# A change to a kernel

A Trainium2 kernel in raw Bass. Each change is traced through the code before it is run; then its result is given, and at the end why.

## The inputs

The reference program's inputs, by name, type and shape:

~~~text
x: float32 [16, 128, 256]
ctx_1024: float32 [16, 128, 256]
L0_xattn_wq: float32 [256, 256]
L0_xattn_bq: float32 [256]
L0_xattn_wk: float32 [256, 256]
L0_xattn_bk: float32 [256]
L0_xattn_wv: float32 [256, 256]
L0_xattn_bv: float32 [256]
L0_ffn_Wg: float32 [256, 8]
L0_ffn_bg: float32 [8]
L0_ffn_W1: float32 [8, 256, 1024]
L0_ffn_b1: float32 [8, 1024]
L0_ffn_W2: float32 [8, 1024, 256]
L0_ffn_b2: float32 [8, 256]
~~~

## The kernel

This version passes the check below. Parts that the changes do not touch are left out, as marked.

~~~python
from contextlib import ExitStack
import concourse.bass as bass
from concourse import mybir
P = 128
ALU = mybir.AluOpType
ACT = mybir.ActivationFunctionType
AX_X = mybir.AxisListType.X
F32 = mybir.dt.float32
F32R = mybir.dt.float32r
F16 = mybir.dt.float16
BF16 = mybir.dt.bfloat16
I32 = mybir.dt.int32
def build_xattn_moe(nc, x, ctx_in, wq, bq, wk, bk, wv, bv, wg, bg, w1, b1, w2, b2, out):
    NB, S, D = x.shape
    NE, _, F = w1.shape
    HEADS = 16
    HD = D // HEADS
    DC = D // P
    FC = F // P
    HC = HEADS // DC
    GH = 4
    NG = HEADS // GH
    VW = 32
    U = 4
    NU = NB // U
    N = NB * S
    TPE = N // P
    ITEM = 2 * P
    ROW = D + NE
    SKIP = 2 * N
    SCALE = 1.0 / HD ** 0.5
    TOPK = 2
# ... lines 33 to 38 left out
    table = nc.dram_tensor("token_table", [N, ROW], F32).ap()
    table_v = table.rearrange("(b s) d -> b s d", s=S)
    with ExitStack() as stack:
        def sb(name, shape, dt=F32):
            return stack.enter_context(nc.sbuf_tensor(name, shape, dt))
        def sem(name):
            return stack.enter_context(nc.semaphore(name))
        ident = sb("ident", [P, P])
        head_mask = sb("head_mask", [P, HC])
        earlier = sb("earlier", [P, P], BF16)
        ones_bf = sb("ones_bf", [P, P], BF16)
        iota_s = sb("iota_s", [P, P])
        iota_c = sb("iota_c", [P, P])
        codes = sb("codes", [P, U, NE])
# ... lines 53 to 55 left out
        tok1 = sb("tok1", [P, NB])
# ... lines 57 to 64 left out
        NBR = NE * FC + 2 * DC
# ... lines 66 to 89 left out
        rstd2 = sb("rstd2", [P, 1])
        xn2 = sb("xn2", [P, D])
        xn2T = sb("xn2T", [P, DC, P])
        lg = sb("lg", [P, U, NE])
        lgs = sb("lgs", [P, U, NE])
        ex = sb("ex", [P, U, NE])
        pr = sb("pr", [P, U, NE])
        pr2 = sb("pr2", [P, U, NE])
        eq = sb("eq", [P, U, NE])
        t4 = sb("t4", [P, 4, U])
        top = sb("top", [P, TOPK, U])
        code = sb("code", [P, TOPK, U])
        onehot = sb("onehot", [P, TOPK, U, NE])
        ohr = sb("ohr", [P, TOPK, U, NE])
        ohw = sb("ohw", [P, TOPK, U, NE])
        wtop = sb("wtop", [P, TOPK, U])
        cw = sb("cw", [P, U, NE])
        picked = sb("picked", [P, U, NE], BF16)
        before = sb("before", [P, U, NE], BF16)
        run = sb("run", [P, NE], BF16)
        rank = sb("rank", [P, TOPK, U])
        rank_i = sb("rank_i", [P, TOPK, U], I32)
        tile_i = sb("tile_i", [P, TOPK, U], I32)
        slot_i = sb("slot_i", [P, TOPK, U], I32)
        slot_f = sb("slot_f", [P, TOPK, U])
        col_f = sb("col_f", [P, TOPK, U])
        hot_s = sb("hot_s", [P, TOPK * U, P], F16)
        hot_c = sb("hot_c", [P, TOPK * U, P], F16)
        ids = sb("ids", [P, NE * TPE])
        ids_f = sb("ids_f", [P, NE * TPE])
        ids_get = sb("ids_get", [P, NE * TPE], I32)
        ids_put = sb("ids_put", [P, NE * TPE], I32)
        cnt_f = sb("cnt_f", [P, NE])
# ... lines 123 to 150 left out
        ps = stack.enter_context(nc.psum_tensor("ps", [P, 8, 512], F32))
        PT, OB, MB = 4, 6, 7
        RK = D
# ... lines 154 to 190 left out
        lg_read = sem("logits_read")
        lg_s = sem("logits_shifted")
        ex_s = sem("router_exp_done")
        cw_s = sem("combine_weights_done")
        cw_out = sem("combine_weights_stored")
        pick_s = sem("choices_done")
        rank_read = sem("ranks_read")
        rank_ps = sem("ranks_in_psum")
        hot_s_done = sem("onehots_done")
        ids_ps = sem("ids_in_psum")
        ids_s = sem("ids_added")
        run_s = sem("totals_done")
        cnt_ps = sem("counts_in_psum")
# ... lines 204 to 226 left out
        def wait_alone(eng, signal, value):
            if not isinstance(value, int):
                if eng.engine not in wait_registers:
                    wait_registers[eng.engine] = eng.alloc_register(f"wait_value_{len(wait_registers)}")
                eng.reg_mov(wait_registers[eng.engine], value)
                value = wait_registers[eng.engine]
            eng.wait_ge(consts, 1)
            eng.wait_ge(signal, value)
        def groups(eng, body):
            body(0, False)
            with eng.Fori(1, NU - 1) as q:
                body(q, False)
            body(NU - 1, True)
        @block.sync
        def _(sp):
            sp.dma_start(x_all[:, 0:U, :], x_v[:, 0:U, :]).then_inc(x_in[0], 16)
            sp.dma_start(ctx_sb[:], ctx_in[0]).then_inc(ctx_s, 16)
            sp.dma_start(x_all[:, U:, :], x_v[:, U:, :]).then_inc(x_in[1], 16)
            for b in range(2):
                sp.wait_ge(xcT_ps, b + 1)
                sp.dma_start(ctx_sb[:], ctx_in[b + 1]).then_inc(ctx_s, 16)
            def store_cw(q):
                sp.wait_ge(cw_s, q + 1)
                sp.dma_start(table_v[bass.ds(q * U, U), :, D:ROW].rearrange("b s e -> s b e"),
                             cw[:]).then_inc(cw_out, 16)
            def body(q, last):
                for u in range(U):
                    b = q * U + u
                    sp.wait_ge(x1_s, b + 1)
                    sp.dma_start(out_v[bass.ds(b, 1)].rearrange("o s d -> (o s) d"), x1[:]).then_inc(x1_out, 16)
                    sp.wait_ge(xn2_s, b + 1)
                    sp.dma_start(table_v[bass.ds(b, 1), :, 0:D].rearrange("o s d -> (o s) d"),
                                 xn2[:]).then_inc(xn2_out, 16)
                    if not (last and u >= U - 3):
                        sp.wait_ge(xcT_ps, b + 3)
                        sp.dma_start(ctx_sb[:], ctx_in[bass.ds(b + 3, 1)].rearrange("o s d -> (o s) d")
                                     ).then_inc(ctx_s, 16)
                    if u == 3 and not (isinstance(q, int) and q == 0):
                        store_cw(q - 1)
            groups(sp, body)
            store_cw(NU - 1)
            sp.wait_ge(x1_out, NB * 16)
            sp.wait_ge(xn2_out, NB * 16)
            sp.wait_ge(cw_out, NU * 16)
            with sp.Fori(0, NE // 2 - 1) as pair:
                for par in range(2):
                    sp.wait_ge(lo1_done, pair * 2 + (par + 1))
                    sp.wait_ge(lo2_done, pair * 2 + (par + 1))
                    e = pair * 2 + (par + 2)
                    sp.dma_start(w1_raw[par][:], w1_v[bass.ds(e, 1)].rearrange("o p c f -> (o p) c f")
                                 ).then_inc(w_in[par], 16)
                    sp.dma_start(w2_raw[par][:], w2_v[bass.ds(e, 1)].rearrange("o p c d -> (o p) c d")
                                 ).then_inc(w_in[par], 16)
            sp.wait_ge(lists, 1)
            done = sp.alloc_register("sp_items_done")
            sp.reg_mov(done, 0)
            for e in range(NE):
                n = sp.value_load(items[0:1, e:e + 1], min_val=2, max_val=N // ITEM)
                sp.reg_add(done, done, n)
            total = sp.snap(done)
            wait_alone(sp, put_s, (total + 3) * 32)
        @block.tensor
        def _(pe):
            def rank_group(q):
                pe.wait_ge(pick_s, q + 1)
                rk = ps[:, MB, RK:RK + U * NE]
                pe.matmul(rk, earlier[:], picked[:].rearrange("p u e -> p (u e)"), start=True, stop=False)
                pe.matmul(rk, ones_bf[:], before[:].rearrange("p u e -> p (u e)"), start=False, stop=True
                          ).then_inc(rank_ps, 1)
            def place_ids(q):
                pe.wait_ge(hot_s_done, q + 1)
                for k in range(TOPK * U):
                    m = pe.matmul(ps[:, MB, 384:512], hot_s[:, k, :], hot_c[:, k, :],
                                  start=(k == 0), stop=(k == TOPK * U - 1))
                m.then_inc(ids_ps, 1)
            def prep(b):
                pe.wait_ge(consts, 1)
                pe.wait_ge(xn_done, b + 1)
                pe.wait_ge(ctx_s, (b + 1) * 16)
                if isinstance(b, int) and b == 0:
                    pass
                else:
                    pe.wait_ge(v_sb, b)
                for j in range(2 * DC):
                    src = xn if j < DC else ctx_sb
                    m = pe.transpose(ps[:, MB, j * P:(j + 1) * P], src[:, (j % DC) * P:(j % DC + 1) * P], ident[:])
                m.then_inc(xcT_ps, 1)
                pe.wait_ge(xcT_sb, b + 1)
                if isinstance(b, int) and b == 0:
                    pe.wait_ge(wts_in, 64)
                for j in range(2 * DC):
                    w = wq_sb if j < DC else wk_sb
                    src = 0 if j < DC else DC
                    for c in range(DC):
                        m = pe.matmul(ps[:, OB, j * P:(j + 1) * P], w[:, c, (j % DC) * P:(j % DC + 1) * P],
                                      xcT[:, src + c, :], start=(c == 0), stop=(c == DC - 1))
                m.then_inc(qk_ps, 1)
                for c in range(DC):
                    m = pe.matmul(ps[:, MB, 0:D], xcT[:, DC + c, :], wv_sb[:, c, :],
                                  start=(c == 0), stop=(c == DC - 1))
                m.then_inc(v_ps, 1)
            def scores(b):
                pe.wait_ge(qk_sb, b + 1)
                for c in range(DC):
                    pe.wait_ge(kmask_s, b * DC + c + 1)
                    for g in range(HC // GH):
                        m = pe.matmul(ps[:, c * (HC // GH) + g, :], qkT[:, c, :],
                                      kmask[:, c, g * GH:(g + 1) * GH, :], start=True, stop=True)
                    m.then_inc(s_ps, 1)
            def turn_probs(b, g):
                pe.wait_ge(exp_s, b * NG + g + 1)
                if g >= 2:
                    pe.wait_ge(pT_act if g % 2 else pT_dve, b * (NG // 2) + g // 2)
                elif g == 1 and not (isinstance(b, int) and b == 0):
                    pe.wait_ge(lg_read, b)
                for i in range(GH):
                    m = pe.transpose(ps[:, PT + g % 2, i * P:(i + 1) * P], probs[:, g * GH + i, :], ident[:])
                m.then_inc(pT_ps, 1)
            def times_v(b, g, more1):
                pe.wait_ge(pT_act if g % 2 else pT_dve, b * (NG // 2) + g // 2 + 1)
                if g == 0:
                    pe.wait_ge(v_sb, b + 1)
# ... lines 349 to 355 left out
            def body(q, last):
                for u in range(U):
                    b = q * U + u
                    more1 = not (last and u >= U - 1)
                    more2 = not (last and u >= U - 2)
                    turn_probs(b, 0)
                    turn_probs(b, 1)
                    for g in range(NG):
                        times_v(b, g, more1)
                        if g + 2 < NG:
                            turn_probs(b, g + 2)
                    if more1:
                        scores(b + 1)
                    pe.wait_ge(o_sb, b + 1)
                    for g in range(NG):
                        m = pe.transpose(ps[:, PT, g * P:(g + 1) * P], oT_sb[:, g, :], ident[:])
                    m.then_inc(o_ps, 1)
                    if more2:
                        if u == 2 and not (isinstance(q, int) and q == 0):
                            pe.wait_ge(rank_read, q)
                        if u == 3 and not (isinstance(q, int) and q == 0):
                            pe.wait_ge(ids_s, q)
                        prep(b + 2)
                    pe.wait_ge(xn2_s, b + 1)
                    for c in range(DC):
                        m = pe.transpose(ps[:, PT + 1, c * P:(c + 1) * P], xn2[:, c * P:(c + 1) * P], ident[:])
                    m.then_inc(xn2T_ps, 1)
                    pe.wait_ge(xn2T_sb, b + 1)
                    for c in range(DC):
                        m = pe.matmul(ps[:, PT + 1, D + u * NE:D + (u + 1) * NE], xn2T[:, c, :], wg_sb[:, c, :],
                                      start=(c == 0), stop=(c == DC - 1))
                    m.then_inc(lg_ps, 1)
                    if u == 1 and not (isinstance(q, int) and q == 0):
                        rank_group(q - 1)
                    if u == 2 and not (isinstance(q, int) and q == 0):
                        place_ids(q - 1)
            pe.wait_ge(consts, 1)
            pe.wait_ge(small_in, 48)
            pe.transpose(ps[:, PT, 0:NBR], bias_rows[:], ident[0:NBR, 0:NBR]).then_inc(bias_ps, 1)
            prep(0)
            scores(0)
            prep(1)
            groups(pe, body)
            rank_group(NU - 1)
            place_ids(NU - 1)
            pe.wait_ge(run_s, 1)
            pe.matmul(ps[:, PT + 1, 0:NE], ones_bf[:], run[:], start=True, stop=True).then_inc(cnt_ps, 1)
            g = pe.alloc_register("pe_item")
            pe.reg_mov(g, 1)
            chunks = pe.alloc_register("pe_chunks")
            pe.reg_mov(chunks, 0)
            pairs = pe.alloc_register("pe_pairs")
            pe.reg_mov(pairs, 0)
# ... lines 409 to 456 left out
        def _(act):
# ... lines 458 to 470 left out
            def copy_xcT(b):
                act.wait_ge(xcT_ps, b + 1)
                act.copy(xcT[:], ps[:, MB, :].rearrange("p (j n) -> p j n", j=2 * DC)).then_inc(xcT_sb, 1)
            def router_exp(q):
                act.wait_ge(lg_s, q + 1)
                act.activation(ex[:], lgs[:], ACT.Exp).then_inc(ex_s, 1)
            def exp_probs(b, chunks=range(DC)):
                for c in chunks:
# ... lines 479 to 484 left out
            def body(q, last):
                for u in range(U):
                    b = q * U + u
                    for g in (1, 3):
                        act.wait_ge(pT_ps, b * NG + g + 1)
                        if g == 3:
                            act.wait_ge(pv_s, b * NG + 2)
                        act.copy(pT[:, 1, :, :], ps[:, PT + 1, :].rearrange("p (i n) -> p i n", i=GH)
                                 ).then_inc(pT_act, 1)
                    act.wait_ge(pv_s, (b + 1) * NG)
                    act.copy(oT_sb[:], ps[:, OB, :].rearrange("p (g n) -> p g n", g=NG)).then_inc(o_sb, 1)
                    if not (last and u >= U - 1):
                        exp_probs(b + 1, [0])
                    if not (last and u >= U - 2):
                        copy_xcT(b + 2)
                    if not (last and u >= U - 1):
                        exp_probs(b + 1, range(1, DC))
                    act.wait_ge(xn2T_ps, b + 1)
                    act.copy(xn2T[:], ps[:, PT + 1, 0:D].rearrange("p (c n) -> p c n", c=DC)).then_inc(xn2T_sb, 1)
                    if u == 0 and not (isinstance(q, int) and q == 0):
                        router_exp(q - 1)
# ... lines 506 to 512 left out
            def round_weights(par, loads):
                act.wait_ge(w_in[par], loads)
                act.copy(w1_hi[par][:], w1_raw[par][:])
                act.copy(w2_hi[par][:], w2_raw[par][:]).then_inc(hi_done, 1)
# ... lines 517 to 526 left out
            def expert(e, pair, par, last):
                n = act.value_load(more_items[0:1, bass.ds(e, 1)], min_val=1, max_val=N // ITEM - 1)
                act.copy(bias_now[par][:], bias_cols[:, bass.ds(e * FC, FC)]).then_inc(bias_s, 1)
                act.wait_ge(bias_s, e + 1)
                gelu_item(par)
                if not last:
                    round_weights(1 - par, (pair + par + 1) * 32)
                with act.Fori(0, n) as _i:
                    gelu_item(par)
# ... lines 536 to 539 left out
            with act.Fori(0, NE // 2 - 1) as pair:
                for par in range(2):
                    expert(pair * 2 + par, pair, par, False)
            for par in range(2):
                expert(NE - 2 + par, NE // 2 - 1, par, par == 1)
        @block.vector
        def _(dve):
            PER_GROUP = 2 * U + 1 + 4 * U + 31
            step = [0]
            base = [0]
            def did(m):
                step[0] += 1
                m.then_inc(dve_step, 1)
            def settle(own=False):
                if own:
                    wait_alone(dve, dve_step, base[0] + step[0])
                else:
                    dve.wait_ge(dve_step, base[0] + step[0])
            def ln1_stats(q):
                for u in range(U):
                    did(dve.bn_stats(stats[:, u, :],
                                     x_all[:, bass.ds(q * U + u, 1), :].rearrange("p o d -> p (o d)")))
                settle(own=True)
                for u in range(U):
                    did(dve.bn_aggr(mv[:, u, :], stats[:, u, :]))
                settle()
                did(dve.tensor_copy(mean[:, bass.ds(q * U, U)], mv[:, :, 0:1].rearrange("p b o -> p (b o)")))
                dve.tensor_scalar(vare[:, bass.ds(q * U, U)], mv[:, :, 1:2].rearrange("p b o -> p (b o)"),
                                  1e-5, None, ALU.add).then_inc(stats_done, 1)
            def normalise(b, q):
                dve.wait_ge(rstd_done, q + 1)
# ... lines 571 to 574 left out
                dve.tensor_scalar(xn[:], x_all[:, bass.ds(b, 1), :].rearrange("p o d -> p (o d)"),
                                  mean[:, bass.ds(b, 1)], rstd[:, bass.ds(b, 1)],
                                  ALU.subtract, ALU.mult).then_inc(xn_done, 1)
            def copy_qk(b):
                dve.wait_ge(qk_ps, b + 1)
                if not (isinstance(b, int) and b == 0):
                    dve.wait_ge(s_ps, b * DC)
                    dve.wait_ge(kmask_s, b * DC)
                dve.tensor_tensor(qkT[:], ps[:, OB, :].rearrange("p (j n) -> p j n", j=2 * DC),
                                  bias_cols[:, NE * FC:NBR].unsqueeze(2).to_broadcast([P, 2 * DC, P]),
                                  ALU.add).then_inc(qk_sb, 1)
            def copy_v(b):
                dve.wait_ge(v_ps, b + 1)
                if not (isinstance(b, int) and b == 0):
                    dve.wait_ge(pv_s, b * NG)
                dve.tensor_tensor(v_ext[:, :, 0:HD], ps[:, MB, 0:D].rearrange("p (h n) -> p h n", h=HEADS),
                                  bv_bc[:].rearrange("p (h n) -> p h n", h=HEADS), ALU.add).then_inc(v_sb, 1)
            def row_max(b, c):
                dve.wait_ge(s_ps, b * DC + c + 1)
                if c == 0 and not (isinstance(b, int) and b == 0):
                    dve.wait_ge(exp_s, b * NG)
                nb = HC // GH
                dve.tensor_reduce(negmax[:, c * HC:(c + 1) * HC],
                                  ps[:, c * nb:(c + 1) * nb, :].rearrange("p g (h n) -> p (g h) n", h=GH),
                                  AX_X, ALU.max, negate=True).then_inc(max_s, 1)
            def body(q, last):
                step[0] = 0
                base[0] = first_steps + (q * PER_GROUP if isinstance(q, int) and q == 0 else q * PER_GROUP - 31)
                if not last:
                    dve.wait_ge(x_in[1], 16)
                    ln1_stats(q + 1)
                for u in range(U):
                    b = q * U + u
                    more1 = not (last and u >= U - 1)
                    more2 = not (last and u >= U - 2)
                    if more2:
                        normalise(b + 2, q if u < U - 2 else q + 1)
                    for g in (0, 2):
                        dve.wait_ge(pT_ps, b * NG + g + 1)
                        if g == 2:
                            dve.wait_ge(pv_s, b * NG + 1)
                        dve.tensor_copy(pT[:, 0, :, :], ps[:, PT, :].rearrange("p (i n) -> p i n", i=GH)
                                        ).then_inc(pT_dve, 1)
                    if not (isinstance(q, int) and q == 0):
                        (no_route, no_route, route_ranks, route_add)[u](q - 1)
                    if more1:
                        copy_v(b + 1)
                        for c in range(DC):
                            row_max(b + 1, c)
                    dve.wait_ge(o_ps, b + 1)
                    o_v = ps[:, PT, :].rearrange("p (h w) -> p h w", w=VW)
                    did(dve.reciprocal(inv_sum[:], o_v[:, :, HD:HD + 1].rearrange("p h o -> p (h o)")))
                    settle()
                    did(dve.tensor_tensor(att[:].rearrange("p (h n) -> p h n", h=HEADS), o_v[:, :, 0:HD],
                                          inv_sum[:].unsqueeze(2).to_broadcast([P, HEADS, HD]), ALU.mult))
                    settle()
                    if not (isinstance(q, int) and q == 0 and u == 0):
                        dve.wait_ge(x1_out, b * 16)
                    dve.tensor_tensor(x1[:], att[:], x_all[:, bass.ds(b, 1), :].rearrange("p o d -> p (o d)"),
                                      ALU.add).then_inc(x1_s, 1)
                    dve.wait_ge(x1_s, b + 1)
                    did(dve.bn_stats(stats2[:], x1[:]))
                    settle(own=True)
                    did(dve.bn_aggr(mv2[:], stats2[:]))
                    settle()
                    dve.tensor_scalar(vare2[:], mv2[:, 1:2], 1e-5, None, ALU.add).then_inc(var2_s, 1)
                    dve.wait_ge(rstd2_s, b + 1)
                    if not (isinstance(q, int) and q == 0 and u == 0):
                        dve.wait_ge(xn2_out, b * 16)
                    dve.tensor_scalar(xn2[:], x1[:], mv2[:, 0:1], rstd2[:], ALU.subtract, ALU.mult).then_inc(xn2_s, 1)
                    if more2:
                        copy_qk(b + 2)
                    if not (isinstance(q, int) and q == 0):
                        (route_softmax, route_choose, route_place, no_route)[u](q - 1)
                    dve.wait_ge(lg_ps, b + 1)
                    dve.tensor_tensor(lg[:, u, :], ps[:, PT + 1, D + u * NE:D + (u + 1) * NE], bg_bc[:], ALU.add
                                      ).then_inc(lg_read, 1)
            def bc(ap):
                return ap.unsqueeze(2).to_broadcast([P, U, NE])
            def no_route(q):
                pass
            def route_softmax(q):
                dve.wait_ge(lg_read, (q + 1) * U)
                did(dve.tensor_reduce(t4[:, 0, :], lg[:], AX_X, ALU.max))
                settle()
                dve.tensor_tensor(lgs[:], lg[:], bc(t4[:, 0, :]), ALU.subtract).then_inc(lg_s, 1)
                dve.wait_ge(lg_s, q + 1)
            def route_choose(q):
                dve.wait_ge(ex_s, q + 1)
                did(dve.tensor_reduce(t4[:, 1, :], ex[:], AX_X, ALU.add))
                settle()
                did(dve.reciprocal(t4[:, 2, :], t4[:, 1, :]))
                settle()
                did(dve.tensor_tensor(pr[:], ex[:], bc(t4[:, 2, :]), ALU.mult))
                settle()
                src = pr
                for k in range(TOPK):
                    did(dve.tensor_reduce(top[:, k, :], src[:], AX_X, ALU.max))
                    settle()
                    did(dve.tensor_tensor(eq[:], src[:], bc(top[:, k, :]), ALU.is_equal))
                    settle()
                    did(dve.tensor_tensor(eq[:], eq[:], codes[:], ALU.mult))
                    settle()
                    did(dve.tensor_reduce(code[:, k, :], eq[:], AX_X, ALU.max))
                    settle()
                    did(dve.tensor_tensor(onehot[:, k], codes[:], bc(code[:, k, :]), ALU.is_equal))
                    settle()
                    if k == 0:
                        did(dve.scalar_tensor_tensor(pr2[:], onehot[:, 0], -2.0, pr[:], ALU.mult, ALU.add))
                        settle()
                        src = pr2
                if not (isinstance(q, int) and q == 0):
                    dve.wait_ge(rank_ps, q)
                did(dve.tensor_tensor(picked[:], onehot[:, 0], onehot[:, 1], ALU.add))
                did(dve.tensor_copy(before[:, 0, :], run[:]))
                settle()
                for u in range(1, U):
                    did(dve.tensor_tensor(before[:, u, :], before[:, u - 1, :], picked[:, u - 1, :], ALU.add))
                    settle()
                dve.tensor_tensor(run[:], before[:, U - 1, :], picked[:, U - 1, :], ALU.add).then_inc(pick_s, 1)
            def route_ranks(q):
                dve.wait_ge(rank_ps, q + 1)
                rk = ps[:, MB, RK:RK + U * NE].rearrange("p (u e) -> p u e", u=U)
                for k in range(TOPK):
                    m = dve.tensor_tensor(ohr[:, k], onehot[:, k], rk, ALU.mult)
                m.then_inc(rank_read, 1)
                dve.wait_ge(rank_read, q + 1)
            def route_place(q):
                did(dve.tensor_tensor(t4[:, 3, :], top[:, 0, :], top[:, 1, :], ALU.add))
                settle()
                did(dve.tensor_scalar(t4[:, 3, :], t4[:, 3, :], 1e-8, None, ALU.add))
                settle()
                did(dve.reciprocal(t4[:, 2, :], t4[:, 3, :]))
                settle()
                did(dve.tensor_tensor(wtop[:], top[:], t4[:, 2:3, :].to_broadcast([P, TOPK, U]), ALU.mult))
                settle()
                did(dve.tensor_tensor(ohw[:].rearrange("p k u e -> p (k u) e"),
                                      onehot[:].rearrange("p k u e -> p (k u) e"),
                                      wtop[:].rearrange("p k u -> p (k u)").unsqueeze(2).to_broadcast([P, TOPK * U, NE]),
                                      ALU.mult))
                settle()
                if not (isinstance(q, int) and q == 0):
                    dve.wait_ge(cw_out, q * 16)
                dve.tensor_tensor(cw[:], ohw[:, 0], ohw[:, 1], ALU.add).then_inc(cw_s, 1)
                did(dve.tensor_reduce(rank[:], ohr[:], AX_X, ALU.add))
                settle()
                did(dve.tensor_copy(rank_i[:], rank[:]))
                settle()
                did(dve.tensor_scalar(tile_i[:], rank_i[:], 7, None, ALU.arith_shift_right))
                did(dve.tensor_scalar(slot_i[:], rank_i[:], P - 1, None, ALU.bitwise_and))
                settle()
                did(dve.tensor_copy(slot_f[:], slot_i[:]))
                did(dve.scalar_tensor_tensor(col_f[:], code[:], -float(TPE), tile_i[:], ALU.mult, ALU.add))
                settle()
                for k in range(TOPK):
                    for u in range(U):
                        dve.tensor_scalar(hot_s[:, k * U + u, :], iota_s[:], slot_f[:, k, u:u + 1], None, ALU.is_equal)
                        m = dve.tensor_scalar(hot_c[:, k * U + u, :], iota_c[:], col_f[:, k, u:u + 1],
                                              tok1[:, bass.ds(q * U + u, 1)], ALU.is_equal, ALU.mult)
                m.then_inc(hot_s_done, 1)
            def route_add(q):
                dve.wait_ge(ids_ps, q + 1)
                dve.tensor_tensor(ids[:], ids[:], ps[:, MB, 384:512], ALU.add).then_inc(ids_s, 1)
            did(dve.memset(v_ext[:], 0.0))
            did(dve.memset(ids[:], 0.0))
            did(dve.memset(run[:], 0.0))
            settle()
            did(dve.memset(v_ext[:, :, HD:HD + 1], 1.0))
            dve.wait_ge(x_in[0], 16)
            ln1_stats(0)
            dve.wait_ge(bias_ps, 1)
            did(dve.tensor_copy(bias_cols[:], ps[:, PT, 0:NBR]))
            dve.wait_ge(bcast_in, 48)
            dve.wait_ge(consts, 1)
# ... lines 749 to 755 left out
            copy_qk(1)
            first_steps = step[0]
            counts = []
            def counted(q, last):
                body(q, last)
                counts.append(step[0])
            groups(dve, counted)
            assert counts[1] == PER_GROUP, counts
            for part in (route_softmax, route_choose, route_ranks, route_place, route_add):
                part(NU - 1)
            dve.wait_ge(ids_s, NU)
            dve.wait_ge(pick_s, NU)
            dve.tensor_copy(cnt_f[:], run[:]).then_inc(run_s, 1)
            dve.wait_ge(cnt_ps, 1)
            dve.wait_ge(run_s, 1)
            did(dve.tensor_scalar(cnt_f[:], ps[:, PT + 1, 0:NE], float(ITEM - 1), None, ALU.add))
            settle()
            did(dve.tensor_copy(cnt_i[:], cnt_f[:]))
            settle()
            did(dve.tensor_scalar(cnt_i[:], cnt_i[:], ITEM.bit_length() - 1, None, ALU.arith_shift_right))
            settle()
            did(dve.tensor_scalar(items[:], cnt_i[:], 2.0, None, ALU.max))
# ... lines 778 to 788 left out
            def take_item(k):
# ... lines 790 to 794 left out
                dve.wait_ge(xt_hi, k)
                dve.tensor_tensor(xT_lo[:], turned, xT_hi[:].bitcast(F32), ALU.subtract).then_inc(xt_sb, 1)
            dve.wait_ge(lists, 1)
            dve.memset(cw_next[:], 0.0).then_inc(xt_sb, 1)
# ... lines 799 to 831 left out
            def expert(e, par):
                n = dve.value_load(items[0:1, bass.ds(e, 1)], min_val=2, max_val=N // ITEM)
                if par is not None:
                    dve.wait_ge(hi_done, e + 1)
                    dve.tensor_tensor(w2_lo[par][:], w2_raw[par][:], w2_hi[par][:].bitcast(F32), ALU.subtract
                                      ).then_inc(lo2_done, 1)
                with dve.Fori(0, n) as _i:
                    item(e)
# ... lines 840 to 845 left out
        def _(pool):
            n = [0]
            def did(m):
                n[0] += 1
                m.then_inc(pool_step, 1)
            def settle():
                pool.wait_ge(pool_step, n[0])
# ... lines 853 to 875 left out
            def ln1_rstd(q):
                pool.wait_ge(stats_done, q + 1)
                pool.tensor_tensor(rstd[:, bass.ds(q * U, U)], vare[:, bass.ds(q * U, U)], minus_half[:, 0:U], ALU.pow
                                   ).then_inc(rstd_done, 1)
            def mask_keys(b):
                pool.wait_ge(qk_sb, b + 1)
                for c in range(DC):
                    pool.tensor_tensor(kmask[:, c, :, :], qkT[:, DC + c:DC + c + 1, :].to_broadcast([P, HC, P]),
                                       head_mask[:].unsqueeze(2).to_broadcast([P, HC, P]), ALU.mult
                                       ).then_inc(kmask_s, 1)
            def body(q, last):
                if not last:
                    ln1_rstd(q + 1)
                for u in range(U):
                    b = q * U + u
                    pool.wait_ge(var2_s, b + 1)
                    pool.tensor_tensor(rstd2[:], vare2[:], minus_half[:, 0:1], ALU.pow).then_inc(rstd2_s, 1)
                    if not (last and u >= U - 2):
                        pool.wait_ge(s_ps, (b + 2) * DC)
                        mask_keys(b + 2)
            def add_rows():
                for half in range(2):
                    pool.indirect_dma_start(out_rows, bass.IndirectOffsetOnAxis(put_idx[:, half:half + 1], 0),
                                            yw[half][:], None, bounds_check=N - 1, oob_is_err=False,
                                            compute_op=ALU.add).then_inc(put_s, 16)
            for rows_of in (put_idx, put_next, put_new):
                pool.memset(rows_of[:], SKIP).then_inc(put_q, 1)
# ... lines 903 to 912 left out
            def w1_low_part(par, e):
                wait_alone(pool, hi_done, e + 1)
                pool.tensor_tensor(w1_lo[par][:], w1_raw[par][:], w1_hi[par][:].bitcast(F32), ALU.subtract
                                   ).then_inc(lo1_done, 1)
            w1_low_part(0, 0)
            pool.tensor_tensor(w2_lo[0][:], w2_raw[0][:], w2_hi[0][:].bitcast(F32), ALU.subtract
                               ).then_inc(lo2_done, 1)
            pool.wait_ge(lists, 1)
            pool.wait_ge(xn2_out, NB * 16)
            pool.wait_ge(cw_out, NU * 16)
            pool.wait_ge(x1_out, NB * 16)
            g = pool.alloc_register("pool_item")
            pool.reg_mov(g, 1)
            def get_rows():
                for half in range(2):
                    pool.indirect_dma_start(rows[half][:], None, table,
                                            bass.IndirectOffsetOnAxis(get_idx[:, half:half + 1], 0)
                                            ).then_inc(gat, 16)
            def put_rows(k, col):
# ... lines 932 to 936 left out
                wait_alone(pool, put_q, k * 3 + 2)
                pool.tensor_copy(put_new[:], ids_put[:, bass.ds(col, 2)]).then_inc(put_q, 1)
                wait_alone(pool, y_s, k)
                add_rows()
            def item(e, i, par=None):
                k = pool.snap(g)
                col = e * TPE + i * 2
                wait_alone(pool, xt_sb, k)
                pool.tensor_copy(get_idx[:], ids_get[:, bass.ds(col, 2)]).then_inc(idx_s, 1)
                wait_alone(pool, idx_s, k)
                get_rows()
# ... lines 948 to 951 left out
            def expert(e, par):
                m = pool.value_load(more_items[0:1, bass.ds(e, 1)], min_val=1, max_val=N // ITEM - 1)
                item(e, 0, par)
                with pool.Fori(0, m) as i:
                    item(e, i + 1)
# ... lines 957 to 967 left out
_INS = ["x", "ctx_1024", "L0_xattn_wq", "L0_xattn_bq", "L0_xattn_wk", "L0_xattn_bk", "L0_xattn_wv", "L0_xattn_bv",
        "L0_ffn_Wg", "L0_ffn_bg", "L0_ffn_W1", "L0_ffn_b1", "L0_ffn_W2", "L0_ffn_b2"]
def kernel(**inputs):
# ... lines 971 to 976 left out
    for name in _INS:
        a = _np.ascontiguousarray(inputs[name])
        arrays[f"in_{name}"] = a
        args.append(nc.dram_tensor(f"in_{name}", a.shape, _mybir.dt.from_np(a.dtype), kind="ExternalInput").ap())
    shape = arrays["in_x"].shape
    args.append(nc.dram_tensor("out_0", shape, _mybir.dt.float32, kind="ExternalOutput").ap())
# ... lines 983 to 986 left out
~~~

## The check

Each version is built for the chip and then run in the instruction-level simulator with its race detector on. The run must end, and the outputs must be finite and agree with the reference within bounds. A version can fail by a data race, a semaphore race, a deadlock, NaN or inf, wrong values, a read of memory that it has not written, or a refusal by the build. The simulator fills memory that was never written with NaN and refuses most reads of bytes that still belong to an earlier tile.

## Change 1, to the kernel above

~~~diff
--- before.py
+++ after.py
@@ -93,20 +93,24 @@
         lg = sb("lg", [P, U, NE])
         lgs = sb("lgs", [P, U, NE])
         ex = sb("ex", [P, U, NE])
-        pr = sb("pr", [P, U, NE])
-        pr2 = sb("pr2", [P, U, NE])
+        lgm = sb("lgm", [P, U, NE])
         eq = sb("eq", [P, U, NE])
-        t4 = sb("t4", [P, 4, U])
+        biggest = sb("biggest", [P, TOPK, U])
+        ex_sum = sb("ex_sum", [P, U])
+        den = sb("den", [P, U])
+        inv_den = sb("inv_den", [P, U])
         top = sb("top", [P, TOPK, U])
         code = sb("code", [P, TOPK, U])
         onehot = sb("onehot", [P, TOPK, U, NE])
         ohr = sb("ohr", [P, TOPK, U, NE])
+        oht = sb("oht", [P, TOPK, U, NE])
         ohw = sb("ohw", [P, TOPK, U, NE])
         wtop = sb("wtop", [P, TOPK, U])
         cw = sb("cw", [P, U, NE])
         picked = sb("picked", [P, U, NE], BF16)
-        before = sb("before", [P, U, NE], BF16)
         run = sb("run", [P, NE], BF16)
+        picks = sb("picks", [P, NE], BF16)
+        pick_sums = sb("pick_sums", [P, 2, NE], BF16)
         rank = sb("rank", [P, TOPK, U])
         rank_i = sb("rank_i", [P, TOPK, U], I32)
         tile_i = sb("tile_i", [P, TOPK, U], I32)
@@ -267,7 +271,7 @@
             store_cw(NU - 1)
             sp.wait_ge(x1_out, NB * 16)
             sp.wait_ge(xn2_out, NB * 16)
-            sp.wait_ge(cw_out, NU * 16)
+            sp.wait_ge(cw_out, (NU + 1) * 16)
             with sp.Fori(0, NE // 2 - 1) as pair:
                 for par in range(2):
                     sp.wait_ge(lo1_done, pair * 2 + (par + 1))
@@ -290,9 +294,13 @@
             def rank_group(q):
                 pe.wait_ge(pick_s, q + 1)
                 rk = ps[:, MB, RK:RK + U * NE]
-                pe.matmul(rk, earlier[:], picked[:].rearrange("p u e -> p (u e)"), start=True, stop=False)
-                pe.matmul(rk, ones_bf[:], before[:].rearrange("p u e -> p (u e)"), start=False, stop=True
-                          ).then_inc(rank_ps, 1)
+                pk = picked[:].rearrange("p u e -> p (u e)")
+                pe.matmul(rk, earlier[:], pk, start=True, stop=False)
+                for d in range(1, U):
+                    pe.matmul(rk[:, d * NE:], ones_bf[:], pk[:, :(U - d) * NE], start=False, stop=False)
+                for u in range(U):
+                    m = pe.matmul(rk[:, u * NE:(u + 1) * NE], ones_bf[:], run[:], start=False, stop=(u == U - 1))
+                m.then_inc(rank_ps, 1)
             def place_ids(q):
                 pe.wait_ge(hot_s_done, q + 1)
                 for k in range(TOPK * U):
@@ -373,7 +381,7 @@
                     if more2:
                         if u == 2 and not (isinstance(q, int) and q == 0):
                             pe.wait_ge(rank_read, q)
-                        if u == 3 and not (isinstance(q, int) and q == 0):
+                        if u == 0 and not (isinstance(q, int) and q == 0):
                             pe.wait_ge(ids_s, q)
                         prep(b + 2)
                     pe.wait_ge(xn2_s, b + 1)
@@ -387,7 +395,7 @@
                     m.then_inc(lg_ps, 1)
                     if u == 1 and not (isinstance(q, int) and q == 0):
                         rank_group(q - 1)
-                    if u == 2 and not (isinstance(q, int) and q == 0):
+                    if u == 3 and not (isinstance(q, int) and q == 0):
                         place_ids(q - 1)
             pe.wait_ge(consts, 1)
             pe.wait_ge(small_in, 48)
@@ -397,9 +405,10 @@
             prep(1)
             groups(pe, body)
             rank_group(NU - 1)
+            pe.wait_ge(ids_s, NU)
             place_ids(NU - 1)
             pe.wait_ge(run_s, 1)
-            pe.matmul(ps[:, PT + 1, 0:NE], ones_bf[:], run[:], start=True, stop=True).then_inc(cnt_ps, 1)
+            pe.matmul(ps[:, PT + 1, 0:NE], ones_bf[:], picks[:], start=True, stop=True).then_inc(cnt_ps, 1)
             g = pe.alloc_register("pe_item")
             pe.reg_mov(g, 1)
             chunks = pe.alloc_register("pe_chunks")
@@ -544,7 +553,8 @@
                 expert(NE - 2 + par, NE // 2 - 1, par, par == 1)
         @block.vector
         def _(dve):
-            PER_GROUP = 2 * U + 1 + 4 * U + 31
+            ROUTE_STEPS = 31
+            PER_GROUP = 2 * U + 1 + 4 * U + ROUTE_STEPS
             step = [0]
             base = [0]
             def did(m):
@@ -599,7 +609,7 @@
                                   AX_X, ALU.max, negate=True).then_inc(max_s, 1)
             def body(q, last):
                 step[0] = 0
-                base[0] = first_steps + (q * PER_GROUP if isinstance(q, int) and q == 0 else q * PER_GROUP - 31)
+                base[0] = first_steps + (0 if isinstance(q, int) and q == 0 else q * PER_GROUP - ROUTE_STEPS)
                 if not last:
                     dve.wait_ge(x_in[1], 16)
                     ln1_stats(q + 1)
@@ -615,10 +625,13 @@
                             dve.wait_ge(pv_s, b * NG + 1)
                         dve.tensor_copy(pT[:, 0, :, :], ps[:, PT, :].rearrange("p (i n) -> p i n", i=GH)
                                         ).then_inc(pT_dve, 1)
-                    if not (isinstance(q, int) and q == 0):
-                        (no_route, no_route, route_ranks, route_add)[u](q - 1)
+                        if not (isinstance(q, int) and q == 0):
+                            route(q - 1, u, g // 2)
                     if more1:
                         copy_v(b + 1)
+                    if not (isinstance(q, int) and q == 0):
+                        route(q - 1, u, 2)
+                    if more1:
                         for c in range(DC):
                             row_max(b + 1, c)
                     dve.wait_ge(o_ps, b + 1)
@@ -645,99 +658,120 @@
                     if more2:
                         copy_qk(b + 2)
                     if not (isinstance(q, int) and q == 0):
-                        (route_softmax, route_choose, route_place, no_route)[u](q - 1)
+                        route(q - 1, u, 3)
                     dve.wait_ge(lg_ps, b + 1)
                     dve.tensor_tensor(lg[:, u, :], ps[:, PT + 1, D + u * NE:D + (u + 1) * NE], bg_bc[:], ALU.add
                                       ).then_inc(lg_read, 1)
+                if not (isinstance(q, int) and q == 0):
+                    route_add(q - 1)
             def bc(ap):
                 return ap.unsqueeze(2).to_broadcast([P, U, NE])
-            def no_route(q):
-                pass
-            def route_softmax(q):
-                dve.wait_ge(lg_read, (q + 1) * U)
-                did(dve.tensor_reduce(t4[:, 0, :], lg[:], AX_X, ALU.max))
+            def experts(ap):
+                return ap.rearrange("p k u -> p (k u)").unsqueeze(2).to_broadcast([P, TOPK * U, NE])
+            def flat(ap):
+                return ap.rearrange("p k u e -> p (k u) e")
+            def route(q, u, place):
+                if (u, place) == (0, 0):
+                    dve.wait_ge(lg_read, (q + 1) * U)
+                    largest(0, lg)
+                    did(dve.tensor_tensor(eq[:], lg[:], bc(biggest[:, 0, :]), ALU.is_equal))
+                    dve.tensor_tensor(lgs[:], lg[:], bc(biggest[:, 0, :]), ALU.subtract).then_inc(lg_s, 1)
+                elif (u, place) == (0, 1):
+                    first_of_equals(0)
+                elif (u, place) == (0, 2):
+                    did(dve.scalar_tensor_tensor(lgm[:], onehot[:, 0], -1e30, lg[:], ALU.mult, ALU.add))
+                    settle()
+                    largest(1, lgm)
+                    dve.wait_ge(lg_s, q + 1)
+                elif (u, place) == (0, 3):
+                    did(dve.tensor_tensor(eq[:], lgm[:], bc(biggest[:, 1, :]), ALU.is_equal))
+                    settle()
+                elif (u, place) == (1, 0):
+                    first_of_equals(1)
+                elif (u, place) == (1, 1):
+                    dve.wait_ge(rank_ps, q + 1)
+                    did(dve.tensor_copy(run[:], picks[:]))
+                    did(dve.tensor_tensor(picked[:], onehot[:, 0], onehot[:, 1], ALU.add))
+                    settle()
+                    did(dve.tensor_tensor(pick_sums[:, 0], picked[:, 0], picked[:, 1], ALU.add))
+                    dve.tensor_tensor(pick_sums[:, 1], picked[:, 2], picked[:, 3], ALU.add).then_inc(pick_s, 1)
+                    dve.wait_ge(pick_s, q + 1)
+                elif (u, place) == (1, 2):
+                    dve.wait_ge(ex_s, q + 1)
+                    did(dve.tensor_reduce(ex_sum[:], ex[:], AX_X, ALU.add))
+                    for k in range(TOPK):
+                        did(dve.tensor_tensor(oht[:, k], onehot[:, k], ex[:], ALU.mult))
+                    settle()
+                elif (u, place) == (1, 3):
+                    did(dve.tensor_reduce(top[:], oht[:], AX_X, ALU.add))
+                    did(dve.tensor_tensor(pick_sums[:, 0], pick_sums[:, 0], pick_sums[:, 1], ALU.add))
+                    settle()
+                    did(dve.tensor_tensor(picks[:], run[:], pick_sums[:, 0], ALU.add))
+                    did(dve.tensor_tensor(den[:], top[:, 0, :], top[:, 1, :], ALU.add))
+                    settle()
+                elif (u, place) == (2, 0):
+                    did(dve.scalar_tensor_tensor(den[:], ex_sum[:], 1e-8, den[:], ALU.mult, ALU.add))
+                    settle()
+                    did(dve.reciprocal(inv_den[:], den[:]))
+                    settle()
+                elif (u, place) == (2, 1):
+                    dve.wait_ge(rank_ps, q + 2)
+                    rk = ps[:, MB, RK:RK + U * NE].rearrange("p (u e) -> p u e", u=U)
+                    for k in range(TOPK):
+                        m = dve.tensor_tensor(ohr[:, k], onehot[:, k], rk, ALU.mult)
+                    m.then_inc(rank_read, 1)
+                    did(dve.tensor_tensor(wtop[:], top[:], inv_den[:].unsqueeze(1).to_broadcast([P, TOPK, U]),
+                                          ALU.mult))
+                    dve.wait_ge(rank_read, q + 1)
+                    settle()
+                elif (u, place) == (2, 2):
+                    did(dve.tensor_tensor(flat(ohw[:]), flat(onehot[:]), experts(wtop[:]), ALU.mult))
+                    did(dve.tensor_reduce(rank[:], ohr[:], AX_X, ALU.add))
+                    settle()
+                    did(dve.tensor_copy(rank_i[:], rank[:]))
+                elif (u, place) == (2, 3):
+                    dve.wait_ge(cw_out, (q + 1) * 16)
+                    dve.tensor_tensor(cw[:], ohw[:, 0], ohw[:, 1], ALU.add).then_inc(cw_s, 1)
+                    settle()
+                    did(dve.tensor_scalar(tile_i[:], rank_i[:], 7, None, ALU.arith_shift_right))
+                    did(dve.tensor_scalar(slot_i[:], rank_i[:], P - 1, None, ALU.bitwise_and))
+                    settle()
+                elif (u, place) == (3, 0):
+                    did(dve.tensor_copy(slot_f[:], slot_i[:]))
+                    did(dve.scalar_tensor_tensor(col_f[:], code[:], -float(TPE), tile_i[:], ALU.mult, ALU.add))
+                    settle()
+                    one_hots(q, 0, 0, 2)
+                elif (u, place) == (3, 1):
+                    one_hots(q, 0, 2, U)
+                elif (u, place) == (3, 2):
+                    one_hots(q, 1, 0, 2)
+                elif (u, place) == (3, 3):
+                    one_hots(q, 1, 2, U).then_inc(hot_s_done, 1)
+            def largest(k, values):
+                did(dve.tensor_reduce(biggest[:, k, :], values[:], AX_X, ALU.max))
                 settle()
-                dve.tensor_tensor(lgs[:], lg[:], bc(t4[:, 0, :]), ALU.subtract).then_inc(lg_s, 1)
-                dve.wait_ge(lg_s, q + 1)
-            def route_choose(q):
-                dve.wait_ge(ex_s, q + 1)
-                did(dve.tensor_reduce(t4[:, 1, :], ex[:], AX_X, ALU.add))
+            def first_of_equals(k):
                 settle()
-                did(dve.reciprocal(t4[:, 2, :], t4[:, 1, :]))
+                did(dve.tensor_tensor(eq[:], eq[:], codes[:], ALU.mult))
                 settle()
-                did(dve.tensor_tensor(pr[:], ex[:], bc(t4[:, 2, :]), ALU.mult))
+                did(dve.tensor_reduce(code[:, k, :], eq[:], AX_X, ALU.max))
                 settle()
-                src = pr
-                for k in range(TOPK):
-                    did(dve.tensor_reduce(top[:, k, :], src[:], AX_X, ALU.max))
-                    settle()
-                    did(dve.tensor_tensor(eq[:], src[:], bc(top[:, k, :]), ALU.is_equal))
-                    settle()
-                    did(dve.tensor_tensor(eq[:], eq[:], codes[:], ALU.mult))
-                    settle()
-                    did(dve.tensor_reduce(code[:, k, :], eq[:], AX_X, ALU.max))
-                    settle()
-                    did(dve.tensor_tensor(onehot[:, k], codes[:], bc(code[:, k, :]), ALU.is_equal))
-                    settle()
-                    if k == 0:
-                        did(dve.scalar_tensor_tensor(pr2[:], onehot[:, 0], -2.0, pr[:], ALU.mult, ALU.add))
-                        settle()
-                        src = pr2
-                if not (isinstance(q, int) and q == 0):
-                    dve.wait_ge(rank_ps, q)
-                did(dve.tensor_tensor(picked[:], onehot[:, 0], onehot[:, 1], ALU.add))
-                did(dve.tensor_copy(before[:, 0, :], run[:]))
+                did(dve.tensor_tensor(onehot[:, k], codes[:], bc(code[:, k, :]), ALU.is_equal))
                 settle()
-                for u in range(1, U):
-                    did(dve.tensor_tensor(before[:, u, :], before[:, u - 1, :], picked[:, u - 1, :], ALU.add))
-                    settle()
-                dve.tensor_tensor(run[:], before[:, U - 1, :], picked[:, U - 1, :], ALU.add).then_inc(pick_s, 1)
-            def route_ranks(q):
-                dve.wait_ge(rank_ps, q + 1)
-                rk = ps[:, MB, RK:RK + U * NE].rearrange("p (u e) -> p u e", u=U)
-                for k in range(TOPK):
-                    m = dve.tensor_tensor(ohr[:, k], onehot[:, k], rk, ALU.mult)
-                m.then_inc(rank_read, 1)
-                dve.wait_ge(rank_read, q + 1)
-            def route_place(q):
-                did(dve.tensor_tensor(t4[:, 3, :], top[:, 0, :], top[:, 1, :], ALU.add))
-                settle()
-                did(dve.tensor_scalar(t4[:, 3, :], t4[:, 3, :], 1e-8, None, ALU.add))
-                settle()
-                did(dve.reciprocal(t4[:, 2, :], t4[:, 3, :]))
-                settle()
-                did(dve.tensor_tensor(wtop[:], top[:], t4[:, 2:3, :].to_broadcast([P, TOPK, U]), ALU.mult))
-                settle()
-                did(dve.tensor_tensor(ohw[:].rearrange("p k u e -> p (k u) e"),
-                                      onehot[:].rearrange("p k u e -> p (k u) e"),
-                                      wtop[:].rearrange("p k u -> p (k u)").unsqueeze(2).to_broadcast([P, TOPK * U, NE]),
-                                      ALU.mult))
-                settle()
-                if not (isinstance(q, int) and q == 0):
-                    dve.wait_ge(cw_out, q * 16)
-                dve.tensor_tensor(cw[:], ohw[:, 0], ohw[:, 1], ALU.add).then_inc(cw_s, 1)
-                did(dve.tensor_reduce(rank[:], ohr[:], AX_X, ALU.add))
-                settle()
-                did(dve.tensor_copy(rank_i[:], rank[:]))
-                settle()
-                did(dve.tensor_scalar(tile_i[:], rank_i[:], 7, None, ALU.arith_shift_right))
-                did(dve.tensor_scalar(slot_i[:], rank_i[:], P - 1, None, ALU.bitwise_and))
-                settle()
-                did(dve.tensor_copy(slot_f[:], slot_i[:]))
-                did(dve.scalar_tensor_tensor(col_f[:], code[:], -float(TPE), tile_i[:], ALU.mult, ALU.add))
-                settle()
-                for k in range(TOPK):
-                    for u in range(U):
-                        dve.tensor_scalar(hot_s[:, k * U + u, :], iota_s[:], slot_f[:, k, u:u + 1], None, ALU.is_equal)
-                        m = dve.tensor_scalar(hot_c[:, k * U + u, :], iota_c[:], col_f[:, k, u:u + 1],
-                                              tok1[:, bass.ds(q * U + u, 1)], ALU.is_equal, ALU.mult)
-                m.then_inc(hot_s_done, 1)
+            def one_hots(q, k, first, end):
+                for u in range(first, end):
+                    dve.tensor_scalar(hot_s[:, k * U + u, :], iota_s[:], slot_f[:, k, u:u + 1], None, ALU.is_equal)
+                    m = dve.tensor_scalar(hot_c[:, k * U + u, :], iota_c[:], col_f[:, k, u:u + 1],
+                                          tok1[:, bass.ds(q * U + u, 1)], ALU.is_equal, ALU.mult)
+                return m
             def route_add(q):
                 dve.wait_ge(ids_ps, q + 1)
+                dve.wait_ge(ids_s, q + 1)
                 dve.tensor_tensor(ids[:], ids[:], ps[:, MB, 384:512], ALU.add).then_inc(ids_s, 1)
             did(dve.memset(v_ext[:], 0.0))
-            did(dve.memset(ids[:], 0.0))
-            did(dve.memset(run[:], 0.0))
+            dve.memset(picks[:], 0.0).then_inc(rank_ps, 1)
+            dve.memset(ids[:], 0.0).then_inc(ids_s, 1)
+            dve.memset(cw[:], 0.0).then_inc(cw_out, 16)
             settle()
             did(dve.memset(v_ext[:, :, HD:HD + 1], 1.0))
             dve.wait_ge(x_in[0], 16)
@@ -760,12 +794,13 @@
                 body(q, last)
                 counts.append(step[0])
             groups(dve, counted)
-            assert counts[1] == PER_GROUP, counts
-            for part in (route_softmax, route_choose, route_ranks, route_place, route_add):
-                part(NU - 1)
-            dve.wait_ge(ids_s, NU)
-            dve.wait_ge(pick_s, NU)
-            dve.tensor_copy(cnt_f[:], run[:]).then_inc(run_s, 1)
+            assert counts[1] == PER_GROUP and counts[0] == PER_GROUP - ROUTE_STEPS, counts
+            for u in range(U):
+                for place in range(4):
+                    route(NU - 1, u, place)
+            route_add(NU - 1)
+            dve.wait_ge(ids_s, NU + 1)
+            dve.tensor_copy(cnt_f[:], picks[:]).then_inc(run_s, 1)
             dve.wait_ge(cnt_ps, 1)
             dve.wait_ge(run_s, 1)
             did(dve.tensor_scalar(cnt_f[:], ps[:, PT + 1, 0:NE], float(ITEM - 1), None, ALU.add))
@@ -919,7 +954,7 @@
                                ).then_inc(lo2_done, 1)
             pool.wait_ge(lists, 1)
             pool.wait_ge(xn2_out, NB * 16)
-            pool.wait_ge(cw_out, NU * 16)
+            pool.wait_ge(cw_out, (NU + 1) * 16)
             pool.wait_ge(x1_out, NB * 16)
             g = pool.alloc_register("pool_item")
             pool.reg_mov(g, 1)
~~~

### Trace

1. Hunks in order.
   - Buffers: `pr`, `pr2`, `t4`, `before` go; `lgm`, `biggest`, `ex_sum`, `den`, `inv_den`, `oht`, `picks`, `pick_sums` come.
   - SP: the final `cw_out` wait becomes `(NU + 1) * 16`.
   - PE `rank_group`: one matmul with `earlier`, three shifted ones, four with `run`, all in bank MB at RK.
   - PE body: the `ids_s` wait moves to u=0 and `place_ids` to u=3. The tail gains an `ids_s` wait, and the count matmul reads `picks`.
   - DVE: `ROUTE_STEPS`, the base formula, routing cut into 16 places, `route_add` at body end.
   - DVE start: memsets increment `rank_ps` by 1, `ids_s` by 1, `cw_out` by 16.
   - DVE tail and Pool: waits raised to NU + 1.

2. Shapes. The MB transposes fill 512 columns with 2·DC blocks, so DC=2 and D=256, RK=256. `ids` is [P, NE*TPE], added to columns 384:512, so NE*TPE=128 with TPE=NB. Rank columns are 256 to 256+4·NE. Growth is `oht` (32·NE bytes) plus a few small tiles, against `pr`, `pr2`, `t4`, `before` removed. That is a few hundred bytes at most, and the total cannot be formed.

3. Does the did count still equal 31? By place: (0,0) 2, (0,1) 3, (0,2) 2, (0,3) 1, total 8. (1,0) 3, (1,1) 3, (1,2) 3, (1,3) 4, total 21. (2,0) 2, (2,1) 1, (2,2) 3, (2,3) 2, total 29. (3,0) 2, total 31. `one_hots` and `route_add` have none. Group 0 has no routing, so it counts `PER_GROUP - ROUTE_STEPS`. Base for group q is `first_steps + q * PER_GROUP - 31`, which matches. `first_steps` is read from `step[0]`, so dropping two did memsets shifts it consistently.

4. `rank_ps` now has two incrementing engines. Values: memset gives 1. Route(0) place (1,1) waits for 1, and PE's first increment needs `pick_s` 1, which follows that wait. Place (2,1) of route(0) waits for 2, meaning `rank_group(0)`. Route(1) place (1,1) waits for 2, so PE has read the old `run` and `picked`. The last route waits for NU and then NU+1. No other increment can meet any of these waits early.

5. Are ranks right? Columns of token group u get `earlier`·picked[u]. `rk[:, d*NE:]` with `pk[:, :(U - d) * NE]` adds picked[u-d] for d=1..3. Then `run` is added to each u. The first matmul has start=True over all rank columns, so their bits are set and the rest add. `run` is a copy of `picks`, the total before the group; `picks` becomes run + all four picked after (1,3). Per-partition counts in bf16 are at most NB, exact for small integers. The sum equals that of the old `before`.

6. Are `run` and `picked` complete when PE reads them? `settle()` follows both, and only then does the instruction carrying `pick_s` issue. `pick_sums[:, 0]` is a did op, settled in (1,2) before (1,3) reads it; `pick_sums[:, 1]` is covered by the `pick_s` wait. `picks` is settled at the end of (1,3) and copied in the next group. PE reads `run`, not `picks`, meanwhile.

7. Router arithmetic. (0,0) computes `biggest`, settles, then `eq` and `lgs`. (0,1) settles before `eq*codes`. (0,2) masks with -1e30 and settles before the maximum. (0,3) rewrites `eq` after the reduce has settled. `lg[:, 0]` is overwritten only at the end of u=0, after (0,2)'s settles cover the read of `lg`. Weights: e_k/(e1+e2+1e-8·sum) equals p_k/(p1+p2+1e-8). Ties still fall to the largest code.

8. `ex` is read in (1,2) after `ex_s`. ACT's `router_exp(q-1)` sits at the end of its u=0 and needs `lg_s` from (0,0), issued earlier in the same u. ACT's next `ex` write needs the following `lg_s`, after (1,2)'s settle. `lgs` is rewritten only after `ex_s` was seen. No cycle appears.

9. MB columns 384:512. In group q, `place_ids(q-1)` follows prep at u=3. PE's next MB write is prep at u=0 of group q+1, behind `ids_s` ≥ q+1. `ids_s` is 1 from the memset plus q adds, the q-th being `route_add(q-1)`. For q=1 the wait is 1, met by the memset, with no ids in the bank yet. PE then waits for a `route_add` that waits for `ids_ps`, already incremented, so this cannot stall.

10. Could DVE read MB in `copy_v` while `place_ids` writes the same bank? The next `copy_v` follows DVE waits on `pT_ps` from `turn_probs`, which PE issues after `place_ids`; matmuls complete in program order, as the Trainium skill's TensorE page states. `route_add` itself waits for `ids_ps`. Likewise `rank_group` at u=1 precedes u=2's `turn_probs`. ACT's `copy_xcT` is finished through the `xcT_sb` wait inside prep.

11. Rank read at (2,1): PE's u=2 prep waits `rank_read` q. In the last group u=2 has no prep; the next MB writer is `place_ids`, behind `hot_s_done`, after the read. In the tail, `rank_group(NU-1)` needs `pick_s` NU, raised after `route_add(NU-2)` in DVE order. Then `ids_s` NU equals 1+(NU-1) adds, which is met.

12. `hot_s` and `hot_c` are rewritten at (3,0) of the next group, after `route_add` saw `ids_ps`. The old write guard is preserved. `slot_f`, `col_f`, `code`, `rank_i` are each settled before their readers. `wtop` and `inv_den` settle too; the broadcast over the middle dimension is an ordinary step-0 read.

13. `cw_out` mixes a DVE increment of 16 with DMA increments. Route(0) waits for 16: only the memset can provide it, because `store_cw(0)` needs `cw_s` 1, raised after the wait. Route(1) waits for 32: memset plus all 16 of store 0. Final waits use (NU+1)*16 on both SP and Pool. Ordering is sound. The Trainium skill's DMA page, however, advises a dedicated semaphore that is 0 at first DMA use, and its overview gives compute increments as 1. Here the value is 16 at the first store. Arithmetic is unaffected, since the DMA adds to the value; whether a builder check objects is not shown.

14. `ids` memset to first add: `dve.wait_ge(ids_s, q + 1)` with q=0 closes it. `picks` for the counts: settled long before `run_s`, and PE reads it with no later writer. `cnt_f` is copied, then `run_s` is waited before reuse. The left-out list-building lines come after the DVE wait `ids_s` NU+1; whether another engine waits on a changed semaphore there is not visible.

15. Weighing. No race, cycle, wrong count or unwritten read follows from the printed lines. The riskiest new access is `place_ids` at u=3 against the next group's prep in MB, closed by `pe.wait_ge(ids_s, q)` at u=0. The remaining doubt is the shared `cw_out` increment. The forecast is a pass.

Verdict before the run: it passes the check (chance of passing: 77 in 100).

### Result

The version passed the check.

## Why change 1 passed

A near version read memory that it had not written, or went out of bounds:

~~~text
RuntimeError: Attempt to read data for sbuf tensor picks (id: 71) accessed memory that's uninitialized
~~~

From that version to this one (the hunks that bear on the fault; 8 others are left out):

~~~diff
--- before.py
+++ after.py
@@ -690,9 +690,6 @@
                     first_of_equals(1)
                 elif (u, place) == (1, 1):
-                    if not (isinstance(q, int) and q == 0):
-                        dve.wait_ge(rank_ps, q)
-                        did(dve.tensor_copy(run[:], picks[:]))
-                    else:
-                        did(dve.memset(run[:], 0.0))
+                    dve.wait_ge(rank_ps, q + 1)
+                    did(dve.tensor_copy(run[:], picks[:]))
                     did(dve.tensor_tensor(picked[:], onehot[:, 0], onehot[:, 1], ALU.add))
                     settle()
@@ -719,5 +716,5 @@
                     settle()
                 elif (u, place) == (2, 1):
-                    dve.wait_ge(rank_ps, q + 1)
+                    dve.wait_ge(rank_ps, q + 2)
                     rk = ps[:, MB, RK:RK + U * NE].rearrange("p (u e) -> p u e", u=U)
                     for k in range(TOPK):
@@ -771,7 +767,10 @@
             def route_add(q):
                 dve.wait_ge(ids_ps, q + 1)
+                dve.wait_ge(ids_s, q + 1)
                 dve.tensor_tensor(ids[:], ids[:], ps[:, MB, 384:512], ALU.add).then_inc(ids_s, 1)
             did(dve.memset(v_ext[:], 0.0))
-            did(dve.memset(ids[:], 0.0))
+            dve.memset(picks[:], 0.0).then_inc(rank_ps, 1)
+            dve.memset(ids[:], 0.0).then_inc(ids_s, 1)
+            dve.memset(cw[:], 0.0).then_inc(cw_out, 16)
             settle()
             did(dve.memset(v_ext[:, :, HD:HD + 1], 1.0))
~~~

The easiest break is the first read of `picks`, in place (1, 1). `groups` calls `body(0, False)`, and that body does no routing. The first routing is therefore `route(q - 1, ...)` in the first trip of `Fori(1, NU - 1)`. There `q - 1` is a register expression, not the integer 0, although its value is 0.

The near version relied on `if not (isinstance(q, int) and q == 0)` in place (1, 1). Inside the loop that test is always true. The emitted code was `did(dve.tensor_copy(run[:], picks[:]))`, and the `memset(run)` branch never reached the loop. No earlier line wrote `picks`, which is what the message about uninitialized `picks` says.

This version writes it before any group: `dve.memset(picks[:], 0.0).then_inc(rank_ps, 1)`. Place (1, 1) then waits `rank_ps` ≥ q + 1, which is 1 on the first trip, so the copy follows the memset. PE's increments shift by one, so `rank_group(0)` is awaited as q + 2 = 2.

In the same way the memsets of `ids` and `cw` bring the semaphores `ids_s` to 1 and `cw_out` to 16, with final waits of NU + 1 and (NU + 1) * 16. The rule comes from the code and the message.

The trace in hindsight. The forecast was right. Step 4 decided it: the memset gives `rank_ps` 1, and place (1, 1) waits for 1 before copying `picks`. It treats this only as semaphore counting. It does not say that the memset is also the first write of `picks`, or that an `isinstance` guard cannot see the first routed group inside `Fori`.

The recount in step 3 gives 8, 21, 29 and 31.

The result settles the doubt of step 13 for the build and simulator: `cw_out` at 16 before the first store is accepted. On a chip this is not run, and the Trainium skill's DMA page asks for 0 at first DMA use. Step 14's doubt about left-out waits also closes for the simulator.

To carry over. When a routing step runs one group late inside a register loop, check that the first value of each carried buffer is written before the loop, because an `isinstance(q, int) and q == 0` guard does not fire on the loop's first trip where `q` is a register expression. Where an initial write also increments a semaphore, recount every wait on it.
